# A change to a kernel

A Trainium2 kernel in raw Bass. Each change is traced through the code before it is run; then its result is given, and at the end why.

## The inputs

From the reference program:

~~~python
kernel_name = 'mk_gnn_resnorm_d4_gnn_r32_eda0b3'
~~~

The reference program's inputs, by name, type and shape:

~~~text
x: float32 [3125, 64]
src: int32 [100000]
dst: int32 [100000]
edge_attr_16: float32 [100000, 16]
edge_attr_64: float32 [100000, 64]
edge_attr_9: float32 [100000, 9]
edge_type_64: int32 [100000]
edge_weight1: float32 [100000, 1]
L0_gnn_W_l: float32 [64, 64]
L0_gnn_b_l: float32 [64]
L0_gnn_W_r: float32 [64, 64]
L0_gnn_b_r: float32 [64]
L0_gnn_W_e: float32 [16, 64]
L0_gnn_att: float32 [4, 16]
L0_gnn_bias: float32 [64]
L0_gnn_gamma: float32 [64]
L0_gnn_beta: float32 [64]
L1_gnn_Wq: float32 [64, 128]
L1_gnn_Cqk: float32 [64, 9, 128]
L1_gnn_Cv: float32 [64, 9, 128]
L1_gnn_k_w1: float32 [64, 64]
L1_gnn_k_b1: float32 [64]
L1_gnn_k_w2: float32 [64, 128]
L1_gnn_k_b2: float32 [128]
L1_gnn_v_w1: float32 [64, 64]
L1_gnn_v_b1: float32 [64]
L1_gnn_v_w2: float32 [64, 128]
L1_gnn_v_b2: float32 [128]
L1_gnn_W_out: float32 [128, 64]
L1_gnn_W_self: float32 [64, 64]
L1_gnn_gamma: float32 [64]
L1_gnn_beta: float32 [64]
L2_gnn_Wq: float32 [64, 64]
L2_gnn_bq: float32 [64]
L2_gnn_Wk: float32 [64, 64]
L2_gnn_bk: float32 [64]
L2_gnn_Wv: float32 [64, 64]
L2_gnn_bv: float32 [64]
L2_gnn_Wo: float32 [64, 64]
L2_gnn_bo: float32 [64]
L2_gnn_Wf: float32 [64, 64]
L2_gnn_bf: float32 [64]
L2_gnn_gamma: float32 [64]
L2_gnn_beta: float32 [64]
L3_gnn_basis: float32 [64, 64, 64]
L3_gnn_comp: float32 [64, 64]
L3_gnn_bias: float32 [64]
L3_gnn_res_w: float32 [64, 64]
L3_gnn_res_b: float32 [64]
L3_gnn_gamma: float32 [64]
L3_gnn_beta: float32 [64]
~~~

## The kernel

This version passes the check below. Parts that the changes do not touch are left out, as marked.

~~~python
import concourse.bass as bass
from concourse import mybir
from contextlib import ExitStack
F32 = mybir.dt.float32
I32 = mybir.dt.int32
BF16 = mybir.dt.bfloat16
F32R = mybir.dt.float32r
ALU = mybir.AluOpType
ACT = mybir.ActivationFunctionType
AX = mybir.AxisListType
NODES, EDGES, D = 3125, 100000, 64
P = 128
K = 25
NP = NODES // K
NPAD = P * K
C = 8
J = 784
NCH = J // C
EPAD = P * J
RELS = 64
SH = 9
# ... lines 22 to 24 left out
ROW = [s + h for s, h in zip(SUMS, HEADS)]
NEG = -1.0e30
GROUPS = [(k, min(4, K - k)) for k in range(0, K, 4)]
assert NP * K == NODES and NCH % 2 == 0 and EPAD >= EDGES
W_COLS = {}
_at = 0
for _n, _w in (("W_l", 64), ("W_r", 64), ("Wq1", 128), ("W_self", 64), ("k_w1", 64), ("v_w1", 64), ("Wk", 64),
               ("Wv", 64), ("Wq2", 64), ("Wf", 64), ("Wo", 64), ("res_w", 64), ("comp", 64)):
    W_COLS[_n] = (_at, _at + _w)
    _at += _w
W_ALL = _at
V_NAMES = ["b_l", "b_r", "zero_q0", "zero_q1", "zero_s", "bk", "bv", "bq", "bf", "att", "bias0", "gamma0", "beta0",
# ... lines 37 to 50 stand in the diff
    carry_tabs = [dram(f"carry{l}", [NPAD, ROW[l]]) for l in range(4)]
    relidx = dram("relidx", [P, J], I32)
    spread = dram("spread", [EPAD, 64])
    spread_q = dram("spread_q", [EPAD, 128])
    wkv_tab = dram("wkv_tab", [EPAD, 256])
    uses = {}
    def unique(name):
        uses[name] = uses.get(name, 0) + 1
        return name if uses[name] == 1 else f"{name}_{uses[name]}"
    top = ExitStack()
    with top:
        def sb(name, shape, dt=F32, ctx=top):
            return ctx.enter_context(nc.sbuf_tensor(unique(name), shape, dt))
        X = sb("X", [P, K, D])
# ... lines 65 to 70 left out
        IDENT = sb("IDENT", [P, P])
# ... lines 72 to 82 left out
        parked = top.enter_context(nc.semaphore("parked"))
# ... lines 84 to 88 left out
        def phase_semaphore(name):
            sem = nc.alloc_semaphore(unique(name))
            open_semaphores.append(sem)
            return sem
        def vec(name, n=1):
            return VEC[:, V_AT[name]:V_AT[name] + 64 * n]
        def wcol(a, b=None):
            return W[:, W_COLS[a][0]:W_COLS[b or a][1]]
        def over_nodes(v, n=NP):
            return v[0:n, :].unsqueeze(1).to_broadcast([n, K, v.shape[1]])
        class Steps:
            def __init__(self, eng, sem, base=0):
                self.eng, self.sem, self.base, self.n = eng, sem, base, 0
            def do(self, ins):
                ins.then_inc(self.sem, 1)
                self.n += 1
                return ins
            def wait(self, back=0):
                self.eng.wait_ge(self.sem, self.base + (self.n - back))
# ... lines 108 to 118 left out
        def wait(eng, sem, value):
            if not isinstance(value, int) or value > 0:
                eng.wait_ge(sem, value)
                if eng is nc.sync and not isinstance(value, int):
                    eng.sem_inc(parked, 1)
# ... lines 124 to 130 left out
        spread_zeroed = top.enter_context(nc.semaphore("spread_zeroed"))
        carries_nulled = top.enter_context(nc.semaphore("carries_nulled"))
        segments = dst_shifted[0:EPAD].rearrange("(q s) -> q s", s=SEG)
        with ExitStack() as ctx:
# ... lines 135 to 156 left out
            with nc.Block() as block:
                @block.sync
                def _(sp):
# ... lines 160 to 165 left out
                    sp.dma_start(W[:, :], w64).then_inc(loaded, 16)
                    sp.dma_start(TYPES[:, 0, :], src).then_inc(types_in, 16)
                    sp.dma_start(TYPES[:, 1, :], etype).then_inc(types_in, 16)
                    sp.dma_start(X[:, :, :], x.rearrange("(p k) f -> p k f", k=K)).then_inc(loaded, 16)
                    sp.dma_start(VEC[:, :], vecs.to_broadcast([P, V_ALL])).then_inc(loaded, 16)
                    sp.dma_start(WO_T[:, :], wout).then_inc(loaded, 16)
# ... lines 172 to 184 left out
                    for l in range(4):
                        sp.dma_start(carry_tabs[l].rearrange("(p k) f -> p k f", k=K),
                                     NULL[:, sum(ROW[:l]):sum(ROW[:l + 1])].unsqueeze(1)
                                     .to_broadcast([P, K, ROW[l]])).then_inc(carries_nulled, 16)
# ... lines 189 to 193 left out
                def _(pool):
                    nc.gpsimd.memset(ONES[:, :], 1.0).then_inc(consts, 1)
                    nc.gpsimd.memset(IDENT[:, :], 0.0).then_inc(consts, 1)
# ... lines 197 to 201 left out
                    for l in range(4):
                        at = sum(ROW[:l])
                        nc.gpsimd.memset(NULL[:, at:at + SUMS[l]], 0.0).then_inc(nulled, 1)
                        nc.gpsimd.memset(NULL[:, at + SUMS[l]:at + ROW[l]], NEG).then_inc(nulled, 1)
# ... lines 206 to 213 left out
                def _(v):
# ... lines 215 to 272 left out
                def _(pe):
# ... lines 274 to 277 left out
                    nc.tensor.transpose(PR[0][0:64, 0:64], wcol("res_w"), IDENT[0:64, 0:64]).then_inc(tposed, 1)
                    nc.tensor.transpose(PR[1][0:64, 0:64], wcol("comp"), IDENT[0:64, 0:64]).then_inc(tposed, 1)
        def project(weights, n_out, biases, tables, keep, spread_at=None, spread_tab=spread, width=64):
            per = 512 // n_out
            units = [(k, min(per, K - k)) for k in range(0, K, per)]
            with ExitStack() as ctx:
                def s(name):
                    return phase_semaphore(name)
                XT = sb("XT", [64, NPAD], F32, ctx)
# ... lines 287 to 290 left out
                t_done, t_copied, m_done, m_copied, stored = (s("t_done"), s("t_copied"), s("m_done"),
                                                              s("m_copied"), s("stored"))
                with nc.Block() as block:
                    @block.tensor
                    def _(pe):
# ... lines 296 to 312 left out
                    def _(act):
# ... lines 314 to 318 left out
                    def _(v):
                        for u, (k0, m) in enumerate(units):
                            v.wait_ge(m_done, u + 1)
                            nc.vector.tensor_tensor(
                                TAB[:, k0:k0 + m, :],
                                PO[u % 4][:, 0:m * n_out].rearrange("p (k n) -> p k n", k=m),
                                biases.unsqueeze(1).to_broadcast([P, m, n_out]), ALU.add).then_inc(m_copied, 1)
# ... lines 326 to 330 left out
                    def _(pool):
                        if spread_at is not None:
                            pool.wait_ge(spread_zeroed, 16 * BLANKS)
                            for k in range(K):
                                pool.wait_ge(m_copied, k // per + 1)
                                pool.indirect_dma_start(
                                    out=spread_tab, in_=TAB[0:NP, k, spread_at:spread_at + width], in_offset=None,
                                    out_offset=bass.IndirectOffsetOnAxis(ap=START_AT[0:NP, k:k + 1], axis=0),
                                    bounds_check=EPAD - 1, oob_is_err=False).then_inc(scattered, 16)
                            pool.wait_ge(scattered, 16 * K)
                    @block.sync
# ... lines 342 to 349 stand in the diff
                            sp.wait_ge(m_copied, ready)
                            k1 = min(ready * per, K)
                            for tab, at, width in made:
# ... lines 353 to 359 stand in the diff
                def s(name):
                    return phase_semaphore(name)
                XT = sb("XT", [64, NPAD], F32, ctx)
                XT2 = sb("XT2", [P, NPAD], F32R, ctx)
                XX = sb("XX", [P, K, 2, 64], F32, ctx)
                BASIS = sb("BASIS", [64, P, 64], F32, ctx)
# ... lines 366 to 373 left out
                stored = [s("stored0"), s("stored1")]
# ... lines 375 to 380 left out
                with nc.Block() as block:
                    @block.gpsimd
                    def _(pool):
                        for a in range(2):
                            nc.gpsimd.tensor_copy(XX[:, :, a, :], X[:, :, :]).then_inc(doubled, 1)
                    @block.tensor
                    def _(pe):
# ... lines 388 to 427 left out
                    def _(act):
# ... lines 429 to 438 left out
                        for u in range(0, K * 8, 2):
                            k, g = u // 8, u % 8
                            act.wait_ge(m_done, u + 1)
                            if k >= 2 and g == 0:
                                act.wait_ge(stored[k % 2], 16 * (k // 2))
# ... lines 444 to 446 left out
                    def _(v):
                        for g, (k0, m) in enumerate(GROUPS):
                            v.wait_ge(t_copied, 2 * g + 2)
                            lo = XT2[64:128, k0 * P:(k0 + m) * P]
                            nc.vector.tensor_tensor(lo, PT[g % 2][64:128, 0:m * P], lo.bitcast(F32),
                                                    ALU.subtract).then_inc(t_split, 1)
                        for g in range(8):
                            v.wait_ge(rel_hi, g + 1)
                            nc.vector.tensor_tensor(WLO[:, :, 8 * g:8 * g + 8], by_relation(PO[g % 4]),
                                                    WHI[:, :, 8 * g:8 * g + 8].bitcast(F32),
                                                    ALU.subtract).then_inc(rel_lo, 1)
                        for r in range(4):
                            m = min(8 * r + 8, K) - 8 * r
                            v.wait_ge(res_done, r + 1)
                            nc.vector.tensor_tensor(
                                KEEP[:, 8 * r:8 * r + m, :], PT[r % 2][:, 0:m * 64].rearrange("p (k n) -> p k n", k=m),
                                vec("res_b").unsqueeze(1).to_broadcast([P, m, 64]), ALU.add).then_inc(res_copied, 1)
# ... lines 464 to 466 left out
                        for u in range(1, K * 8, 2):
                            k, g = u // 8, u % 8
                            v.wait_ge(m_done, u + 1)
                            if k >= 2 and g == 1:
                                v.wait_ge(stored[k % 2], 16 * (k // 2))
# ... lines 472 to 474 left out
                    def _(sp):
                        for a in range(2):
                            sp.dma_start(BASIS[:, 64 * a:64 * a + 64, :], basis).then_inc(basis_in, 16)
                        for k in range(K):
                            sp.wait_ge(act_copied, 4 * k + 4)
                            sp.wait_ge(dve_copied, 4 * k + 4)
                            sp.dma_start(rel_v[k, :, :], YS[k % 2][:, :]).then_inc(stored[k % 2], 16)
                        sp.wait_ge(stored[0], 16 * ((K + 1) // 2))
                        sp.wait_ge(stored[1], 16 * (K // 2))
        def row_view(tab, t):
            return tab.rearrange("(p j) f -> p j f", j=J)[:, bass.ds(t * C, C), :]
        def before(n, b):
            return n - (1 - b)
        class Edges:
            def __init__(self, ctx, layer, tables, indices):
# ... lines 490 to 507 left out
                self.idx_in, self.attr_in, self.stored = (
                    [self.sem(f"{name}{b}") for b in range(2)] for name in ("idx_in", "attr_in", "stored"))
                self.rows_in = [[self.sem(f"rows{g}_in{b}") for b in range(2)] for g in range(len(tables))]
                self.ready, self.a_steps, self.b_steps = self.sem("ready"), self.sem("a_steps"), self.sem("b_steps")
                self.args_ready, self.exps_ready = self.sem("args_ready"), self.sem("exps_ready")
                self.decays_ready, self.scanned = self.sem("decays_ready"), self.sem("scanned")
                self.copied_out = self.sem("copied_out")
                if layer in (0, 2):
# ... lines 516 to 520 left out
                    self.raw_in = [self.sem(f"raw_in{b}") for b in range(2)]
                    self.raw_turned, self.held, self.expanded = (self.sem("raw_turned"), self.sem("held"),
                                                                 self.sem("expanded"))
                    self.x_steps, self.first_in = self.sem("x_steps"), self.sem("first_in")
            def sem(self, name):
                return phase_semaphore(name)
            def pair(self, name, shape, dt=F32):
                return [sb(f"{name}{b}", shape, dt, self.ctx) for b in range(2)]
            def bank(self, name):
                return self.ctx.enter_context(nc.psum_tensor(unique(name), [P, 512], F32))
# ... lines 531 to 547 left out
            def turn(self, act, t, n, b, first):
                wait(act, self.raw_in[b], (n + 1) * 16)
                if not first:
                    wait(act, self.expanded, t - 1)
                nc.scalar.activation(self.XI[b][:, :, 1:1 + C], self.RAW[b][:, :, :].rearrange("p j f -> p f j"),
                                     ACT.Copy).then_inc(self.raw_turned, 1)
                if self.layer == 2:
                    self.same_factors(act, t, b, first)
                else:
                    act.sem_inc(parked, 1)
                    nc.scalar.activation(self.HOLD[b][:, :, 1:1 + C],
                                         SAME[:, bass.ds(t * C, C)].unsqueeze(1).to_broadcast([P, 64, C]),
                                         ACT.Copy).then_inc(self.held, 1)
# ... lines 561 to 620 left out
            def sums(self, v, t, n, b, first, rows, weight=None):
                H, FE, R = self.H, self.FE, self.R
                st = Steps(v, self.b_steps, t * (3 if self.weights else 2))
                wait(v, self.decays_ready, (t + 1) * self.n_decays())
                if self.layer == 2:
                    wait(v, self.exps_ready, t + 1)
                if weight is None:
                    w = self.EX[b][:, 1, :, :].unsqueeze(2).to_broadcast([P, H, CH, C])
                    st.do(nc.vector.tensor_tensor(
                        self.MSG[:, 0:FE, 1:1 + C].rearrange("p (h c) j -> p h c j", c=CH),
                        rows.rearrange("p j (h c) -> p h c j", c=CH), w, ALU.mult))
                    st.do(nc.vector.tensor_copy(self.MSG[:, FE:R, 1:1 + C], self.EX[b][:, 1, :, :]))
                else:
                    st.do(nc.vector.tensor_tensor(self.MSG[:, :, 1:1 + C], rows.rearrange("p j f -> p f j"),
                                                  weight.unsqueeze(1).to_broadcast([P, FE, C]), ALU.mult))
                st.do(nc.vector.tensor_copy(self.MSG[:, :, 0:1], SC[1 - b][:, 0:R, C:C + 1]))
                st.wait()
                if not first:
                    wait(v, self.copied_out, (t - 1) * self.n_copies())
                flat = lambda ap: ap.rearrange("p r j -> p (r j)")
                nc.vector.tensor_tensor_scan(flat(SC[b][:, 0:R, :]), flat(self.DEC[b][:, :, :]),
                                             flat(self.MSG[:, :, :]), 0.0, ALU.mult, ALU.add)\
                    .then_inc(self.scanned, 1)
                wait(v, self.scanned, t + 1)
# ... lines 645 to 648 left out
            def factors(self, act, t, n, b, first):
                H, FE, R = self.H, self.FE, self.R
                if self.layer != 3:
                    wait(act, self.args_ready, t + 1)
                if not first:
                    wait(act, self.scanned, t - 1)
                if self.running_max:
                    nc.scalar.activation(self.EX[b][:, :, :, :], self.ARG[:, :, :, :], ACT.Exp)\
                      .then_inc(self.exps_ready, 1)
                    wait(act, self.exps_ready, t + 1)
                    decay = self.EX[b][:, 0, :, :]
                    nc.scalar.activation(self.DEC[b][:, 0:FE, 1:1 + C].rearrange("p (h c) j -> p h c j", c=CH),
                                         decay.unsqueeze(2).to_broadcast([P, H, CH, C]), ACT.Copy)\
                      .then_inc(self.decays_ready, 1)
                    nc.scalar.activation(self.DEC[b][:, FE:R, 1:1 + C], decay, ACT.Copy)\
                      .then_inc(self.decays_ready, 1)
                    return
                if self.layer == 2:
                    nc.scalar.activation(self.EX[b][:, 1, :, :], self.ARG[:, 1, :, :], ACT.Exp)\
                      .then_inc(self.exps_ready, 1)
                else:
                    self.same_factors(act, t, b, first)
# ... lines 671 to 695 left out
        def edges_0(src_ap):
            with ExitStack() as ctx:
# ... lines 698 to 703 left out
                WKV = e.pair("WKV", [P, C, 256])
# ... lines 705 to 711 left out
                attr_t, attr_c, projected, we_in, cleared = (e.sem("attr_t"), e.sem("attr_c"), e.sem("projected"),
                                                             e.sem("we_in"), e.sem("cleared"))
                proj_used = e.sem("proj_used")
                w_in, w2_blank, b2_steps, b2_in = e.sem("w_in"), e.sem("w2_blank"), e.sem("b2_steps"), e.sem("b2_in")
# ... lines 716 to 720 left out
                with nc.Block() as block:
                    @block.sync
                    def _(sp):
# ... lines 724 to 761 left out
                    def _(pool):
# ... lines 763 to 769 left out
                    def _(pe):
# ... lines 771 to 793 left out
                        def step(t, n, b, first, last):
# ... lines 795 to 797 left out
                            nc.tensor.transpose(TR[:, 0:P], ATTR[b][:, :, :].rearrange("p j f -> p (j f)"),
                                                IDENT[:, :]).then_inc(attr_t, 1)
# ... lines 800 to 812 left out
                    def _(act):
                        wait(act, e.ready, e.N_READY)
                        wait(act, w_in, 16 * 6)
                        def ahead(t, n, b, first):
# ... lines 817 to 820 left out
                            nc.scalar.activation(ATTR_T[:, :], TR[:, 0:P], ACT.Copy).then_inc(attr_c, 1)
# ... lines 822 to 828 left out
                        def take_weights(t, n, b, early):
                            if not early:
                                wait(act, wkv_stored[b], n * 16)
                            for cc in range(4):
                                wait(act, wkv_done, t * 4 + (cc + 1))
                                nc.scalar.activation(WKV[b][:, 2 * cc:2 * cc + 2, :].rearrange("p c n -> p (c n)"),
                                                     WK[cc][:, :], ACT.Copy).then_inc(wkv_out, 1)
# ... lines 836 to 849 left out
                    def _(v):
                        wait(v, e.ready, e.N_READY)
                        wait(v, w_in, 16 * 6)
# ... lines 853 to 859 left out
                        def logits(t, n, b, first):
                            T, LG = e.T1, e.LG
                            st = Steps(v, e.a_steps, t * 9)
                            wait(v, e.rows_in[0][b], (n + 1) * (16 * C))
# ... lines 864 to 889 left out
        def edges_2(src_ap):
            with ExitStack() as ctx:
                e = Edges(ctx, 2, [(kv_tab, 128, "src")], {"src": src_ap})
                with nc.Block() as block:
                    @block.sync
                    def _(sp):
# ... lines 896 to 900 left out
                    def _(pool):
# ... lines 902 to 905 left out
                    def _(act):
# ... lines 907 to 917 left out
                    def _(v):
                        wait(v, e.ready, e.N_READY)
                        def scores(t, n, b, first):
                            st = Steps(v, e.a_steps, t * 3)
                            wait(v, e.rows_in[0][b], (n + 1) * (16 * C))
# ... lines 923 to 939 left out
        def edges_3():
            with ExitStack() as ctx:
                e = Edges(ctx, 3, [(rel_tab, 64, "rel")], {"rel": relidx})
                EW = sb("EW", [P, J], F32, ctx)
                ew_in = e.sem("ew_in")
                with nc.Block() as block:
                    @block.sync
                    def _(sp):
                        sp.dma_start(EW[:, :], ew).then_inc(ew_in, 16)
                        chunks(sp, lambda t, n, b, first, last: e.load_indices(sp, t, n, b, first))
                    @block.gpsimd
                    def _(pool):
# ... lines 952 to 954 left out
                    def _(act):
# ... lines 956 to 962 left out
                    def _(v):
                        wait(v, e.ready, e.N_READY)
                        wait(v, ew_in, 16)
                        def step(t, n, b, first, last):
                            wait(v, e.rows_in[0][b], (n + 1) * (16 * C))
                            e.sums(v, t, n, b, first, e.G[0][b][:, :, :], EW[:, bass.ds(t * C, C)])
# ... lines 969 to 1012 stand in the diff
                            if not first:
                                wait(sp, q_expanded, t)
                                wait(sp, asked, t - 1)
                            sp.dma_start(Q[b][:, :, :], row_view(spread_q, t)).then_inc(q_in[b], 16)
                        chunks(sp, step)
                    @block.gpsimd
                    def _(pool):
                        e.constants()
                        pool.indirect_dma_start(out=FIRST_Q[:, :], out_offset=None, in_=q1_tab,
                                                in_offset=bass.IndirectOffsetOnAxis(ap=FIRST_DST[:, 0:1], axis=0))\
                            .then_inc(first_q_in, 16)
                        wait(pool, src_in, 16)
                        def ask(t, n, b):
                            wait(pool, wkv_in[b], (n + 1) * 16)
                            wait(pool, q_expanded, t + 1)
                            nc.gpsimd.tensor_tensor(WKV[b][:, :, 0:128], WKV[b][:, :, 0:128], Q[b][:, :, :], ALU.mult)\
                              .then_inc(asked, 1)
                        def messages(t, n, b):
# ... lines 1031 to 1033 left out
                            nc.gpsimd.tensor_tensor(
                                e.MSG[:, 0:128, 1:1 + C].rearrange("p (h c) j -> p h c j", c=CH),
                                RW[b][:, :, 128:256].rearrange("p j (h c) -> p h c j", c=CH),
                                e.EX[b][:, 1, :, :].unsqueeze(2).to_broadcast([P, 8, CH, C]), ALU.mult)\
                              .then_inc(weighted, 1)
                        def step(t, n, b, first, last):
                            if not first:
                                wait(pool, e.rows_in[0][b], n * (16 * C))
                                wait(pool, q_expanded, t - 1)
                            nc.gpsimd.tensor_copy(HERE[b][:, :], SRC[:, bass.ds(t * C, C)]).then_inc(here, 1)
# ... lines 1044 to 1050 stand in the diff
                                    messages(t - 4, n - 2, b)
                                pool.indirect_dma_start(
                                    out=e.G[0][b][:, col, :], out_offset=None, in_=x1_tab,
                                    in_offset=bass.IndirectOffsetOnAxis(ap=HERE[b][:, col:col + 1], axis=0),
                                ).then_inc(e.rows_in[0][b], 16)
                            if not first:
                                ask(t - 1, before(n, b), 1 - b)
                        chunks(pool, step, 4)
                        messages(NCH - 4, NCH // 2 - 2, 0)
                        ask(NCH - 1, NCH // 2 - 1, 1)
                        for t in range(NCH - 3, NCH):
# ... lines 1062 to 1173 stand in the diff
                            two = slice(2 * which, 2 * which + 2)
                            wait(v, col_done, t * 4 + (which + 1))
                            nc.vector.tensor_tensor(RW[b][:, two, :],
                                                    COLS[which][:, :].rearrange("p (c n) -> p c n", c=2),
                                                    WKV[b][:, two, :], ALU.mult).then_inc(col_used, 1)
                        def expand_q(t, n, b, first):
                            st = Steps(v, q_steps, t * (C - 1))
                            if first:
                                wait(v, first_q_in, 16)
                            wait(v, q_in[b], (n + 1) * 16)
                            wait(v, here, t * 2 + 2)
                            row = FIRST_Q[:, :] if first else Q[1 - b][:, C - 1, :]
                            for j in range(C):
                                ins = nc.vector.scalar_tensor_tensor(out=Q[b][:, j, :], in0=row,
                                                                     scalar=SAME_HERE[b][:, j:j + 1],
                                                                     in1=Q[b][:, j, :], op0=ALU.mult, op1=ALU.add)
                                row = Q[b][:, j, :]
                                if j < C - 1:
                                    st.then(ins)
                            ins.then_inc(q_expanded, 1)
# ... lines 1194 to 1204 left out
                        def sums(t, n, b, first):
                            st = Steps(v, e.b_steps, t * 2)
                            wait(v, e.decays_ready, t * 2 + 2)
                            wait(v, e.scanned, t)
                            st.do(nc.vector.tensor_copy(e.MSG[:, 128:136, 1:1 + C], e.EX[b][:, 1, :, :]))
                            st.do(nc.vector.tensor_copy(e.MSG[:, :, 0:1], SC[1 - b][:, :, C:C + 1]))
                            wait(v, weighted, t + 1)
                            st.wait()
                            if not first:
                                wait(v, e.copied_out, (t - 1) * 2)
                            flat = lambda ap: ap.rearrange("p r j -> p (r j)")
                            nc.vector.tensor_tensor_scan(flat(SC[b][:, :, :]), flat(e.DEC[b][:, :, :]),
                                                         flat(e.MSG[:, :, :]), 0.0, ALU.mult, ALU.add)\
                                .then_inc(e.scanned, 1)
# ... lines 1219 to 1250 stand in the diff
            FE = H * CH
            has_weights = R > FE
            groups = H // 4
            GR = 64 + 4 * has_weights
            with ExitStack() as ctx:
                def s(name):
                    return phase_semaphore(name)
                def bank(name):
                    return ctx.enter_context(nc.psum_tensor(unique(name), [P, 512], F32))
# ... lines 1260 to 1276 left out
                rows_in, carry_in, stored = s("rows_in"), s("carry_in"), s("stored")
# ... lines 1278 to 1283 left out
                tab = carry_tabs[layer]
# ... lines 1285 to 1287 left out
                with nc.Block() as block:
                    @block.gpsimd
                    def _(pool):
                        for k in range(K):
# ... lines 1292 to 1294 left out
                            ).then_inc(rows_in, 16)
                            if k == 12:
                                pool.wait_ge(carries_nulled, 16 * 4)
                                pool.wait_ge(c_row, groups)
                                pool.indirect_dma_start(
                                    out=tab, in_=CROW[:, :], in_offset=None,
                                    out_offset=bass.IndirectOffsetOnAxis(ap=CARRY_AT[:, 0:1], axis=0),
                                    bounds_check=NPAD - 1, oob_is_err=False).then_inc(carried, 16)
                    @block.sync
                    def _(sp):
                        sp.wait_ge(carried, 16)
                        sp.dma_start(GC[:, :, :], tab.rearrange("(p k) f -> p k f", k=K)).then_inc(carry_in, 16)
                        if layer == 3:
                            sp.wait_ge(done, 1)
                            sp.dma_start(out.rearrange("(p k) f -> p k f", k=K), X[N, :, :]).then_inc(stored, 16)
                            sp.wait_ge(stored, 16)
                    @block.tensor
                    def _(pe):
                        for g in range(groups):
# ... lines 1314 to 1318 left out
                            nc.tensor.transpose(CB[:, 0:GR], CS[0:GR, 0, 0:P], IDENT[0:GR, 0:GR]).then_inc(c_back, 1)
# ... lines 1320 to 1346 left out
                    def _(act):
# ... lines 1348 to 1370 left out
                    def _(v):
# ... lines 1372 to 1414 left out
                        v.wait_ge(rows_in, 16 * K)
# ... lines 1416 to 1418 left out
                        tt(GC[N, :, R:WD], GC[N, :, R:WD], MX[N, :, :], ALU.subtract).then_inc(merge_arg, 1)
# ... lines 1420 to 1453 left out
                        def layer_norm(x_ap, turn):
# ... lines 1455 to 1462 left out
                            v.wait_ge(ln_sd, turn)
# ... lines 1464 to 1488 left out
                        if layer == 0:
                            tt(Y[N, :, :], Y[N, :, :], X[N, :, :], ALU.add).then_inc(gelu_in, 1)
                            v.wait_ge(gelu_out, 1)
                        st.then(tt(Y[N, :, :], Y[N, :, :], X[N, :, :], ALU.add))
                        rs = layer_norm(Y[N, :, :], 2 if layer == 2 else 1)
                        tt(X[N, :, :], SQ[N, :, :], rs, ALU.mult).then_inc(done, 1)
        end_phase()
        project(wcol("W_l", "W_r"), 128, vec("b_l", 2), [(xl_tab, 0, 64), (xr_tab, 64, 64)], None, 64)
        blanks.close()
        end_phase()
        edges_0(src)
# ... lines 1500 to 1506 stand in the diff
        end_phase()
        finish_layer(1)
        end_phase()
        project(wcol("Wk", "Wf"), 256, vec("bk", 4), [(kv_tab, 0, 128), (q2_tab, 128, 64)], 192,
                128)
        end_phase()
        edges_2(src)
# ... lines 1514 to 1525 left out
def kernel(**inputs):
# ... lines 1527 to 1531 left out
    def padded(v, rows):
        return np.concatenate([v, np.zeros((rows - v.shape[0],) + v.shape[1:], v.dtype)])
    dst = a["dst"].astype(np.int32)
    w64 = np.concatenate([a["L0_gnn_W_l"], a["L0_gnn_W_r"], a["L1_gnn_Wq"], a["L1_gnn_W_self"], a["L1_gnn_k_w1"],
                          a["L1_gnn_v_w1"], a["L2_gnn_Wk"], a["L2_gnn_Wv"], a["L2_gnn_Wq"], a["L2_gnn_Wf"],
                          a["L2_gnn_Wo"], a["L3_gnn_res_w"], a["L3_gnn_comp"]], axis=1)
    arrays = {
        "x": padded(a["x"], NPAD),
        "dst_shifted": np.concatenate([np.full(1, -1, np.int32), dst, np.full(EPAD - EDGES + J, NODES, np.int32)]),
        "src": padded(a["src"].astype(np.int32), EPAD).reshape(P, J),
# ... lines 1542 to 1548 stand in the diff
        "we": a["L0_gnn_W_e"],
        "cfix": np.concatenate([a["L1_gnn_Cqk"].transpose(1, 0, 2), a["L1_gnn_Cv"].transpose(1, 0, 2)], axis=2)
                .reshape(SH * 64, 256),
        "w2": np.concatenate([a["L1_gnn_k_w2"], a["L1_gnn_v_w2"]], axis=1),
        "b1": np.concatenate([a["L1_gnn_k_b1"], a["L1_gnn_v_b1"]]).reshape(P, 1),
        "b2": np.concatenate([a["L1_gnn_k_b2"], a["L1_gnn_v_b2"]]).reshape(1, 256),
        "wout": a["L1_gnn_W_out"],
        "vecs": np.concatenate([np.zeros(64, f32) if n is None else a[n].reshape(64) for n in _VECS])
# ... lines 1557 to 1566 left out
    graph_kernel(nc, out=out, **args)
    r = run_bass_kernel_spmd(nc, [arrays], core_ids=[0])
    return r.results[0]["out"]
~~~

## The check

Each version is built for the chip and then run in the instruction-level simulator with its race detector on. The run must end, and the outputs must be finite and agree with the reference within bounds. A version can fail by a data race, a semaphore race, a deadlock, NaN or inf, wrong values, a read of memory that it has not written, or a refusal by the build. The simulator fills memory that was never written with NaN and refuses most reads of bytes that still belong to an earlier tile. The race detector takes semaphore waits and drains, with what follows from them, as order. Queue order serves between TensorE's matmuls and transposes, except in the row-tile case below; on another engine it does not order a compute instruction's write after an earlier compute instruction's read, whatever the distance. It also counts as data races, when nothing orders them, two engines on one PSUM bank and 32-partition quadrant, reads included; two matmuls from different row tiles of one tiling mode into one bank and quadrant; and two Pool instructions in which different Q7 cores both read or both write the same 16 partitions, the cores being counted from each operand's start partition. A wait on an engine's compute instruction covers its earlier compute instructions. Most reads of SBUF or PSUM bytes last written under another tensor's name are refused, padding included.

## Change 1, to the kernel above

~~~diff
--- before.py
+++ after.py
@@ -37,14 +37,14 @@
            "gamma1", "beta1", "bo", "gamma2", "beta2", "bias3", "res_b", "gamma3", "beta3"]
 V_AT = {n: i * 64 for i, n in enumerate(V_NAMES)}
 V_ALL = 64 * len(V_NAMES)
-def graph_kernel(nc, x, dst_shifted, src, ea16, ea64t, ea9, etype, ew, w64, we, cfix, w2, b1, b2, wout, vecs, basis,
+def graph_kernel(nc, x, dst_shifted, src, ea16, ea64t, ea9t, etype, ew, w64, we, cfix, w2, b1, b2, wout, vecs, basis,
                  out):
     scratch = {}
     def dram(name, shape, dt=F32):
         scratch[name] = nc.dram_tensor(name, shape, dt, kind="Internal").ap()
         return scratch[name]
     xl_tab, xr_tab = dram("xl_tab", [NPAD, 64]), dram("xr_tab", [NPAD, 64])
-    x1_tab, q1_tab = dram("x1_tab", [NPAD, 64]), dram("q1_tab", [NPAD, 128])
+    x1_tab, q1_tab = dram("x1_tab", [NPAD, 128]), dram("q1_tab", [NPAD, 128])
     kv_tab, q2_tab = dram("kv_tab", [NPAD, 128]), dram("q2_tab", [NPAD, 64])
     rel_tab = dram("rel_tab", [NPAD * RELS, 64])
     scan_tabs = [dram(f"scan{l}", [EPAD, ROW[l]]) for l in range(4)]
@@ -342,8 +342,9 @@
                     def _(sp):
                         for tab, at, width in tables:
                             if at is None:
-                                sp.dma_start(tab.rearrange("(p k) f -> p k f", k=K), X[:, :, :])\
-                                  .then_inc(stored, 16)
+                                for copy in range(0, width, 64):
+                                    sp.dma_start(tab.rearrange("(p k) f -> p k f", k=K)[:, :, copy:copy + 64],
+                                                 X[:, :, :]).then_inc(stored, 16)
                         made = [(tab, at, width) for tab, at, width in tables if at is not None]
                         k0 = 0
                         for ready in (len(units) // 2, len(units)):
@@ -353,7 +354,8 @@
                                 sp.dma_start(tab.rearrange("(p k) f -> p k f", k=K)[:, k0:k1, :],
                                              TAB[:, k0:k1, at:at + width]).then_inc(stored, 16)
                             k0 = k1
-                        sp.wait_ge(stored, 16 * (len(tables) + len(made)))
+                        copies = sum(width // 64 for _, at, width in tables if at is None)
+                        sp.wait_ge(stored, 16 * (copies + 2 * len(made)))
                         sp.wait_ge(spread_zeroed, 16 * BLANKS)
         def project_relations():
             with ExitStack() as ctx:
@@ -969,44 +971,42 @@
                         chunks(v, step)
         def edges_1(src_ap):
             with ExitStack() as ctx:
-                e = Edges(ctx, 1, [(x1_tab, 64, "src")], {"src": src_ap})
-                S9, WKV = e.pair("S9", [P, C, SH + 1]), e.pair("WKV", [P, C, 256])
+                e = Edges(ctx, 1, [(x1_tab, 128, "src")], {"src": src_ap})
+                WKV = e.pair("WKV", [P, C, 256])
                 Q = e.pair("Q", [P, C, 128])
                 FIRST_Q = sb("FIRST_Q", [P, 128], F32, ctx)
                 SRC = sb("SRC", [P, J], I32, ctx)
                 HERE = e.pair("HERE", [P, C], I32)
                 SAME_HERE = e.pair("SAME_HERE", [P, C])
-                XS = sb("XS", [P, C, SH + 1, 64], F32, ctx)
-                WHOLE = 4
-                XF = e.pair("XF", [P, WHOLE, 512])
-                XHI = e.pair("XHI", [P, 1, 512], F32R)
+                SHB, XF = e.pair("SHB", [P, 5, C * P]), e.pair("XF", [P, 5, C * P])
                 RW = e.pair("RW", [P, C, 256])
                 CF = sb("CF", [P, 5, 256], F32, ctx)
-                CHI, CLO = (sb(name, [P, 5 - WHOLE, 256], F32R, ctx) for name in ("CHI", "CLO"))
-                RING = [e.bank(f"RING{i}") for i in range(4)]
+                XT = ctx.enter_context(nc.psum_tensor(unique("XT"), [P, C * P], F32))
                 COLS = [e.bank(f"COLS{i}") for i in range(4)]
-                xs_ready, staged, evacuated, split = (e.sem("xs_ready"), e.sem("staged"), e.sem("evacuated"),
-                                                      e.sem("split"))
+                turned, made = e.sem("turned"), e.sem("made")
+                sh_in = [e.sem(f"sh_in{b}") for b in range(2)]
                 col_done, col_used = e.sem("col_done"), e.sem("col_used")
                 wkv_in, q_in = ([e.sem(f"{name}{b}") for b in range(2)] for name in ("wkv_in", "q_in"))
                 first_q_in, q_steps, q_expanded = e.sem("first_q_in"), e.sem("q_steps"), e.sem("q_expanded")
-                w_in, rounded, c_split = e.sem("w_in"), e.sem("rounded"), e.sem("c_split")
+                w_in, cleared = e.sem("w_in"), e.sem("cleared")
                 src_in, here = e.sem("src_in"), e.sem("here")
                 asked, weighted = e.sem("asked"), e.sem("weighted")
-                def ring(h, k, b):
-                    return (5 * h + k + 2 * b) % 4
                 with nc.Block() as block:
                     @block.sync
                     def _(sp):
                         sp.dma_start(SRC[:, :], src_ap).then_inc(src_in, 16)
                         for ap, source in ((CF[:, 0:4, :], cfix[0:512, :].rearrange("(k p) n -> p k n", p=P)),
-                                           (CF[0:64, 4, :], cfix[512:576, :]),
-                                           (CF[64:128, 4, :], cfix[512:576, :])):
+                                           (CF[0:64, 4, :], cfix[512:576, :])):
                             sp.dma_start(ap, source).then_inc(w_in, 16)
                         def step(t, n, b, first, last):
                             if not first:
-                                wait(sp, xs_ready, (t - 1) * 2)
-                            sp.dma_start(S9[b][:, :, :], row_view(ea9, t)).then_inc(e.attr_in[b], 16)
+                                wait(sp, made, t * 2 - 2)
+                            sp.dma_start(SHB[b][0:64, :, :].rearrange("p k n -> p (k n)"),
+                                         ea9t[bass.ds(t, 1), 0, :].to_broadcast([64, 5 * C * P]))\
+                              .then_inc(sh_in[b], 16)
+                            sp.dma_start(SHB[b][64:128, 0:4, :].rearrange("p k n -> p (k n)"),
+                                         ea9t[bass.ds(t, 1), 1, 0:4 * C * P].to_broadcast([64, 4 * C * P]))\
+                              .then_inc(sh_in[b], 16)
                             if not first:
                                 wait(sp, col_used, t * 4 - 4)
                             sp.dma_start(WKV[b][:, :, :], row_view(wkv_tab, t)).then_inc(wkv_in[b], 16)
@@ -1044,7 +1044,7 @@
                             nc.gpsimd.tensor_copy(SAME_HERE[b][:, :], SAME[:, bass.ds(t * C, C)]).then_inc(here, 1)
                             wait(pool, here, t * 2 + 2)
                             if not first:
-                                wait(pool, xs_ready, (t - 1) * 2)
+                                wait(pool, turned, t - 1)
                             pool.sem_inc(parked, 1)
                             for col in range(C):
                                 if col == 4 and (not isinstance(t, int) or t >= 4):
@@ -1062,112 +1062,67 @@
                             messages(t, t // 2, t % 2)
                     @block.tensor
                     def _(pe):
-                        wait(pe, c_split, 1)
-                        def turn(t, b, h, k, first):
-                            g = t * 2 + h
-                            if k == 4:
-                                holder_half, holder = g, 0
-                            else:
-                                holder_half, holder = g - 1, k + 1
-                            if k == 4 or not (first and h == 0):
-                                if holder < WHOLE:
-                                    wait(pe, evacuated, holder_half * 5 + (holder + 1))
-                                else:
-                                    wait(pe, split, holder_half * (5 - WHOLE) + (holder - WHOLE + 1))
-                            for c in range(4):
+                        wait(pe, w_in, 16 * 2)
+                        wait(pe, cleared, 3)
+                        def turn(t, n, b, first):
+                            wait(pe, e.rows_in[0][b], (n + 1) * (16 * C))
+                            if not first:
+                                wait(pe, made, t * 2)
+                            for c in range(C):
                                 last = nc.tensor.transpose(
-                                    RING[ring(h, k, b)][:, c * P:(c + 1) * P],
-                                    XS[:, 4 * h + c, :, :].rearrange("p s f -> p (s f)")[:, k * P:(k + 1) * P],
-                                    IDENT[:, :])
-                            last.then_inc(staged, 1)
-                        def column(t, b, h, c, first):
-                            which = 2 * h + c // 2
+                                    XT[:, c * P:(c + 1) * P],
+                                    e.G[0][b][:, c, :], IDENT[:, :])
+                            last.then_inc(turned, 1)
+                        def column(t, b, c, first):
+                            which = c // 2
                             if c == 0:
-                                wait(pe, evacuated, t * 10 + (5 * h + WHOLE))
+                                wait(pe, made, t * 2 + 2)
                             if c % 2 == 0 and not first:
                                 wait(pe, col_used, t * 4 + (which - 3))
                             edges_ = slice(c * P, (c + 1) * P)
                             acc = COLS[which][:, (c % 2) * 256:(c % 2 + 1) * 256]
-                            for k in range(WHOLE):
-                                nc.tensor.matmul(acc, XF[h][:, k, edges_], CF[:, k, :], start=(k == 0), stop=False)
-                            if c == 0:
-                                wait(pe, split, (t * 2 + (h + 1)) * (5 - WHOLE))
-                            for k in range(5 - WHOLE):
-                                hi = XHI[h][:, k, edges_]
-                                nc.tensor.matmul(acc, hi, CHI[:, k, :], start=(WHOLE + k == 0), stop=False)
-                                last = nc.tensor.matmul(acc, hi, CLO[:, k, :], start=False, stop=True)
+                            for k in range(5):
+                                last = nc.tensor.matmul(acc, XF[b][:, k, edges_], CF[:, k, :],
+                                                        start=(k == 0), stop=(k == 4))
                             if c % 2 == 1:
                                 last.then_inc(col_done, 1)
-                        def half_step(t, b, h, first, column_before):
-                            wait(pe, xs_ready, t * 2 + (h + 1))
-                            turn(t, b, h, 0, first)
-                            turn(t, b, h, 1, first)
-                            column_before(0)
-                            turn(t, b, h, 2, first)
-                            turn(t, b, h, 3, first)
-                            column_before(1)
-                            turn(t, b, h, 4, first)
-                            column_before(2)
-                            column_before(3)
                         def step(t, n, b, first, last):
                             if first:
-                                half_step(0, 0, 0, True, lambda c: None)
-                            else:
-                                half_step(t, b, 0, False,
-                                          lambda c: column(t - 1, 1 - b, 1, c, isinstance(t, int) and t == 1))
-                            half_step(t, b, 1, first, lambda c: column(t, b, 0, c, first))
+                                turn(0, 0, 0, True)
+                            column(t, b, 0, first)
+                            if not last:
+                                turn(t + 1, n + b, 1 - b, False)
+                            for c in range(1, C):
+                                column(t, b, c, first)
                         chunks(pe, step)
-                        for c in range(4):
-                            column(NCH - 1, 1, 1, c, False)
                     @block.scalar
                     def _(act):
                         wait(act, e.ready, e.N_READY)
-                        def evacuate(t, b, h, first):
-                            if not first:
-                                wait(act, col_done, t * 4 - (2 if h == 0 else 0))
-                            for k in range(5):
-                                wait(act, staged, t * 10 + (5 * h + k + 1))
-                                nc.scalar.activation(XF[h][:, k, :] if k < WHOLE else XHI[h][:, k - WHOLE, :],
-                                                     RING[ring(h, k, b)][:, :], ACT.Copy).then_inc(evacuated, 1)
                         def step(t, n, b, first, last):
-                            evacuate(t, b, 0, first)
-                            evacuate(t, b, 1, first)
+                            if not first:
+                                e.factors(act, t - 1, before(n, b), 1 - b, isinstance(t, int) and t == 1)
                             if not isinstance(t, int) or t >= 2:
                                 e.store_rows(act, t - 2, n - 1, b, isinstance(t, int) and t < 4)
-                            if not first:
-                                e.factors(act, t - 1, before(n, b), 1 - b, isinstance(t, int) and t == 1)
                         chunks(act, step, 4)
+                        e.factors(act, NCH - 1, NCH // 2 - 1, 1, False)
                         e.store_rows(act, NCH - 2, NCH // 2 - 1, 0, False)
-                        e.factors(act, NCH - 1, NCH // 2 - 1, 1, False)
                         e.store_rows(act, NCH - 1, NCH // 2 - 1, 1, False)
                         e.drain_stores(act)
                     @block.vector
                     def _(v):
+                        nc.vector.memset(CF[64:128, 4, :], 0.0).then_inc(cleared, 1)
+                        for b in range(2):
+                            nc.vector.memset(XF[b][64:128, 4, :], 0.0).then_inc(cleared, 1)
                         wait(v, e.ready, e.N_READY)
-                        wait(v, w_in, 16 * 3)
-                        nc.vector.tensor_copy(CHI[:, :, :], CF[:, WHOLE:5, :]).then_inc(rounded, 1)
-                        wait(v, rounded, 1)
-                        nc.vector.tensor_tensor(CLO[:, :, :], CF[:, WHOLE:5, :], CHI[:, :, :].bitcast(F32),
-                                                ALU.subtract).then_inc(c_split, 1)
-                        def outer(t, n, b, first, half):
-                            if half == 0:
-                                wait(v, e.rows_in[0][b], (n + 1) * (16 * C))
-                                wait(v, e.attr_in[b], (n + 1) * 16)
-                            if not first:
-                                wait(v, staged, t * 10 - (5 if half == 0 else 0))
-                            j = slice(4 * half, 4 * half + 4)
-                            nc.vector.tensor_tensor(
-                                XS[:, j, :, :],
-                                e.G[0][b][:, j, :].unsqueeze(2).to_broadcast([P, 4, SH + 1, 64]),
-                                S9[b][:, j, :].unsqueeze(3).to_broadcast([P, 4, SH + 1, 64]), ALU.mult)\
-                              .then_inc(xs_ready, 1)
-                        def lows(t, b, h, first):
-                            if not first:
-                                wait(v, col_done, t * 4 - (2 if h == 0 else 0))
-                            hi = XHI[h][64:P, 0, :]
-                            wait(v, evacuated, t * 10 + (5 * h + 5))
-                            nc.vector.tensor_tensor(hi, RING[ring(h, 4, b)][64:P, :], hi.bitcast(F32),
-                                                    ALU.subtract).then_inc(split, 1)
+                        def outer(t, n, b, first):
+                            wait(v, sh_in[b], (n + 1) * 32)
+                            if not first:
+                                wait(v, col_done, t * 4 - 4)
+                            wait(v, turned, t + 1)
+                            nc.vector.tensor_tensor(XF[b][:, 0:4, :], XT[:, :].unsqueeze(1).to_broadcast([P, 4, C * P]),
+                                                    SHB[b][:, 0:4, :], ALU.mult).then_inc(made, 1)
+                            nc.vector.tensor_tensor(XF[b][0:64, 4, :], XT[0:64, :], SHB[b][0:64, 4, :], ALU.mult)\
+                              .then_inc(made, 1)
                         def product(t, n, b, which):
                             if which == 0:
                                 wait(v, asked, t + 1)
@@ -1219,32 +1174,25 @@
                             wait(v, e.scanned, t + 1)
                         def step(t, n, b, first, last):
                             if first:
-                                for half in range(2):
-                                    outer(0, 0, 0, True, half)
+                                outer(0, 0, 0, True)
                                 expand_q(0, 0, 0, True)
-                            lows(t, b, 0, first)
-                            if not first:
-                                product(t - 1, before(n, b), 1 - b, 2)
-                            if not last:
-                                outer(t + 1, n + b, 1 - b, False, 0)
-                            if not first:
+                            else:
                                 product(t - 1, before(n, b), 1 - b, 3)
                                 logits(t - 1, before(n, b), 1 - b, isinstance(t, int) and t == 1)
                             if not last:
-                                expand_q(t + 1, n + b, 1 - b, False)
-                            lows(t, b, 1, first)
+                                outer(t + 1, n + b, 1 - b, isinstance(t, int) and t == 0)
                             if not isinstance(t, int) or t >= 2:
                                 sums(t - 2, n - 1, b, isinstance(t, int) and t == 2)
                             product(t, n, b, 0)
+                            product(t, n, b, 1)
                             if not last:
-                                outer(t + 1, n + b, 1 - b, False, 1)
-                            product(t, n, b, 1)
+                                expand_q(t + 1, n + b, 1 - b, False)
+                            product(t, n, b, 2)
                         chunks(v, step, 4)
                         end = NCH - 1
-                        sums(end - 1, NCH // 2 - 1, 0, False)
-                        product(end, NCH // 2 - 1, 1, 2)
                         product(end, NCH // 2 - 1, 1, 3)
                         logits(end, NCH // 2 - 1, 1, False)
+                        sums(end - 1, NCH // 2 - 1, 0, False)
                         sums(end, NCH // 2 - 1, 1, False)
         def finish_layer(layer):
             H, R, WD = HEADS[layer], SUMS[layer], ROW[layer]
@@ -1500,7 +1448,7 @@
         end_phase()
         finish_layer(0)
         end_phase()
-        project(wcol("Wq1", "W_self"), 192, vec("zero_q0", 3), [(q1_tab, 0, 128), (x1_tab, None, 64)], 128, 0,
+        project(wcol("Wq1", "W_self"), 192, vec("zero_q0", 3), [(q1_tab, 0, 128), (x1_tab, None, 128)], 128, 0,
                 spread_q, 128)
         end_phase()
         edges_1(src)
@@ -1542,7 +1490,8 @@
         "ea16": padded(a["edge_attr_16"], EPAD),
         "ea64t": padded(a["edge_attr_64"], EPAD).reshape(P, NCH, C // 2, 2, 64).transpose(1, 3, 4, 2, 0)
                  .reshape(NCH, P, 4 * P),
-        "ea9": padded(np.concatenate([a["edge_attr_9"], a["edge_attr_9"][:, SH - 1:]], axis=1), EPAD),
+        "ea9t": padded(np.concatenate([a["edge_attr_9"], np.zeros((EDGES, 1), f32)], axis=1), EPAD)
+                .reshape(P, NCH, C, 5, 2).transpose(1, 4, 3, 2, 0).reshape(NCH, 2, 5 * C * P),
         "etype": padded(a["edge_type_64"].astype(np.int32), EPAD).reshape(P, J),
         "ew": padded(a["edge_weight1"], EPAD).reshape(P, J),
         "w64": w64,
~~~

### Trace

1. Hunks in diff order.
 - Signature: `ea9` becomes `ea9t`; `x1_tab` goes from [3200, 64] to [3200, 128].
 - `project`, sync side: a table with `at is None` is stored in `width/64` copies of X; the final `stored` total is rewritten.
 - `edges_1` declarations: S9, XS, XHI, CHI, CLO and RING go. SHB, a larger XF and `XT` (PSUM, 1024 fp32 per partition) come. Semaphores `turned`, `made`, `sh_in`, `cleared` replace `xs_ready`, `staged`, `evacuated`, `split`, `rounded`, `c_split`.
 - Sync step: two broadcast loads into SHB per chunk.
 - Pool: the G reuse wait is now `turned`.
 - PE: 8 transposes per chunk into XT, 5 fp32 matmuls per column.
 - ACT: the evacuations go, and `factors` precedes `store_rows`.
 - DVE: memsets, a new `outer`, `lows` gone, a new step order and tail.
 - `project` call: width 128. Host: the `ea9t` layout.

2. `project` counts. For layer 1, tables = [(q1,0,128),(x1,None,128)]. Copies at columns 0 and 64 give 2 increments; q1 is stored in two pieces, giving 2. Total 4*16 = 64, and the wait is 16*(2+2) = 64. For calls without None, copies = 0 and the total is 2*len(made), equal to the old sum. Both copies write disjoint columns and together fill all 128 before the phase ends. Closed by `copies + 2 * len(made)`.

3. Layout. Host: reshape (P, NCH, C, 5, 2), transpose to (NCH, 2, 5, C, P). Entry [t, h, k, c, p] is harmonic 2k+h of edge p*J + t*8 + c. SHB partitions 0:64 take h=0, 64:128 take h=1, with columns k*1024 + c*128 + p. A gathered row is [x, x], so XT partition q, column c*128+p, is x[q mod 64]. XF[q,k] is therefore x times harmonic 2k + q//64. CF row k*128+q is cfix row (2k+q//64)*64 + q mod 64. They match. For k=4 only s=8 is real; s=9 would be the upper half, where CF and XF are memset to 0. Values agree.

4. Are unwritten bytes read? SHB[64:128, 4] is never loaded. The DVE reads `SHB[b][:, 0:4, :]` and `SHB[b][0:64, 4, :]`, so that block is unread. XF[64:128, 4] is read by matmul k=4 over all partitions. It comes from the memsets counted by `cleared`, and PE has `wait(pe, cleared, 3)`. CF comes from 2 DMAs under `wait(pe, w_in, 16 * 2)` and its memset half under `cleared`. The memsets touch bytes that neither the DMAs nor `outer` write.

5. PSUM. The old code held 4+4 banks. The new one holds XT (4096 B, 2 banks) plus 4 COLS. Each transpose fills 128 fp32 columns, and the bank edge at 512 falls between c=3 and c=4. `outer` reads both banks in one instruction, which the Trainium skill's advanced page allows on trn2, and it takes only one PSUM input. GpSimd touches none of it. In COLS, the second column of a pair has start=True and clears the bank's bits, but the first column's sum is finished and clearing leaves data alone.

6. Does PE overwrite XT while DVE reads it? turn(t) waits `made` ≥ 2t, both instructions of outer(t-1). outer(t) waits `turned` ≥ t+1; its increment is on the last transpose, and matmuls complete in order by the TensorE page. t=1: made 2. t=50: made 100. t=97: made 194. Ordered both ways.

7. XF[b]: outer(t) waits `col_done` 4t-4, all four pairs of chunk t-2. The step passes first=True only for outer(1), where XF[1] is fresh. outer(2) waits 4, chunk 0's total. column(t,0) waits made 2t+2. COLS: column with which=w waits `col_used` 4t+w-3, exactly product(t-1,w). All exact.

8. SHB[b]: the load for t waits made 2t-2, i.e. outer(t-2). t=1 gives 0, which the helper skips, and SHB[1] is fresh. `sh_in[b]` gains 32 per chunk and the wait is (n+1)*32. Could the next pair of DMAs on that semaphore fill the count early? They are issued only after outer(t) passed this wait and finished, so no. Any stray completion mix is excluded.

9. G[b]: gathers of t wait `turned` ≥ t-1, turn(t-2). No printed reader other than the transposes remains. turn(t) waits rows_in[b] (n+1)*128; turn(t+1) is called with n+b, correct for both parities (t=1: n=0,b=1, next n=1,b=0). Pool waits for the previous fill of that buffer before adding, so counts cannot mix.

10. Deadlock, chunk 0. DVE outer(0) needs turn(0), gathers 0 and SHB 0. outer(1) needs turned 2: column(0,0) needs made 2, then turn(1) needs gathers 1, for which Pool needs q_expanded 0. product(0,0) needs asked 1, from Pool step 1, which needs q_expanded 1 from expand_q(0), already issued. expand_q(1) needs Q load 1, gated by q_expanded 1, and here 4, from Pool step 1. It moves.

11. Middle trip t=50 on DVE: product(49,3), logits(49), outer(51), sums(48), product(50,0..1), expand_q(51), product(50,2). outer(51) needs turn(51), issued after column(50,0), which needs col_used 197 = product(49,0), in trip 49. sums(48) needs weighted 49, i.e. messages(48), in Pool step 52. Does Pool reach it? Step 51's ask(50) needs q_expanded 51 = expand_q(50), trip 49. Step 52 needs q_expanded 51 and turned 51, both earlier; it also needs step 51's gathers, gated by turned 50. exps for 48 come from logits(48), trip 49. No cycle. SP step 51 needs made 100 (outer(50), trip 49), col_used 200 (product(49,3), first in trip 50), q_expanded 51 and asked 50. That precedes outer(51)'s and expand_q(51)'s needs.

12. RW[b]: product(t,0) overwrites what messages(t-2) read. sums(t-2) waits `weighted` t-1 just before it in the trip, so it is ordered. A trip's column 6-7 pair needs col_used 4t from product(t-1,3), first in the trip.

13. ACT order: factors(t-1) waits scanned t-2 (sums(t-3), earlier trip), then store_rows(t-2) follows sums(t-2). sums(t-2) needs store_rows(t-4) only. Tail: factors(97) needs logits(97), and DVE now issues logits(97) before sums(96), so no circle. ARG's reuse wait lies in left-out lines, but logits(t-1) still follows sums(t-3) as in the body.

14. Last trip t=97: PE skips turn(98) by `if not last`, DVE skips outer(98). product(97,3) follows the loop. Whether `chunks` peels the last trip is in left-out lines; the DVE step already relied on `last`.

15. SBUF. Added: SHB 2*20480, XF 2*20480, G growth 4096 = 86016 B. Removed: S9 640, XS 20480, XF 16384, XHI 4096, CHI/CLO 2048 = 43648 B. Net +42368 B. Visible `edges_1` tensors come to about 132 KB. Adding G, SC, MSG, DEC, X, W and VEC leads to an estimate near 200 KB, against about 208 KiB = 212992 B usable. The full total cannot be formed since Edges' and top-level declarations are left out. This remains the open risk.

16. Weighing: every new semaphore count closes exactly, the layout matches, and no wait cycle appears. The riskiest new access is the DVE read of XT against the next transposes, closed by `wait(pe, made, t * 2)`. Space is the residual doubt. The forecast is a pass.

Verdict before the run: it passes the check (chance of passing: 80 in 100).

### Result

The version passed the check. It also gave the right result on a Trainium2 chip.

## Why change 1 passed

A near version failed with a data race:

~~~text
RaceCondition: Serialization hazard (Pool instruction with Q7 core 4 writing SBUF partitions 64-79 then Pool instruction with Q7 core 0 writing SBUF partitions 64-79): the earlier instruction is Pool instruction #924 and engine Pool is only synchronized with Pool instructions through #917 when the current instruction issues; two Q7 cores both reading, or both writing, the same 16 SBUF partitions at the same time can corrupt data and hang the Pool engine (seen on trn2 hardware). Make the Pool engine wait for the earlier instruction's completion before it issues the current one.
Earlier instruction:
[cut]
~~~

From that version to this one:

~~~diff
--- before.py
+++ after.py
@@ -1019,7 +1019,4 @@
                     def _(pool):
                         e.constants()
-                        nc.gpsimd.memset(CF[64:128, 4, :], 0.0).then_inc(cleared, 1)
-                        for b in range(2):
-                            nc.gpsimd.memset(XF[b][64:128, 4, :], 0.0).then_inc(cleared, 1)
                         pool.indirect_dma_start(out=FIRST_Q[:, :], out_offset=None, in_=q1_tab,
                                                 in_offset=bass.IndirectOffsetOnAxis(ap=FIRST_DST[:, 0:1], axis=0))\
@@ -1114,4 +1111,7 @@
                     @block.vector
                     def _(v):
+                        nc.vector.memset(CF[64:128, 4, :], 0.0).then_inc(cleared, 1)
+                        for b in range(2):
+                            nc.vector.memset(XF[b][64:128, 4, :], 0.0).then_inc(cleared, 1)
                         wait(v, e.ready, e.N_READY)
                         def outer(t, n, b, first):
~~~

The easiest place to break was the engine of the three zeroing writes over partitions 64 to 127. The version runs them on VectorE: `nc.vector.memset(CF[64:128, 4, :], 0.0)` and `nc.vector.memset(XF[b][64:128, 4, :], 0.0)`. PE takes them in through `wait(pe, cleared, 3)`, so the matmuls with k=4 read zeros there.

The near version issued the same writes on Pool, straight after `e.constants()`. Cores are counted from the operand's start partition, so a memset starting at 64 has core 0 on partitions 64-79, while an operand starting at 0 has core 4 there. The message reports that pair: core 4 writing, then core 0 writing, with Pool synchronized only through #917 when the earlier write is #924. The earlier one is likely a full-height write in `e.constants()`, whose body is not printed, and the later one is a moved memset: its core 0 on partitions 64-79 means an operand that starts at 64, and these memsets are the only lines that differ. The rule comes from the message. The Trainium skill's GPSIMD page adds that consecutive Pool instructions are no barrier between cores. Moving the writes to VectorE removes these start-64 Pool operands.

The rest holds on printed counts: `wait(pe, made, t * 2)` and `wait(v, turned, t + 1)` order XT both ways, and `wait(v, col_done, t * 4 - 4)` protects XF.

The trace in hindsight. The forecast was right. Steps 6 to 8 decided it with exact counts. Step 4 closed the memsets on `cleared` but never tested the engine and start partition, where the near version failed.

Step 11 is false at "made 100 (outer(50), trip 49)": made 100 is completed by outer(49), issued in trip 48; outer(50) brings 102. Step 13 is false at "sums(t-2) needs store_rows(t-4) only": it also waits `decays_ready` 2t-2, `weighted` t-1 and `scanned` t-2. Step 7 is false at "first=True only for outer(1)": `outer(0, 0, 0, True)` passes it too, and XF[0] is fresh there. None of these closes a cycle or opens a race.

Step 13 on ARG, step 14 on `chunks` and step 15's estimate near 200 KB rested on left-out lines. The build settles the space doubt; the simulator run ended, and the chip gave the right result.

To carry over. When a change adds a memset or copy over part of the partitions, check its engine as well as its semaphore: on Pool, a start partition that differs from an earlier unwaited Pool instruction's can put two Q7 cores on the same 16 partitions.
